# A change to a kernel

A Trainium2 kernel in Tile. Each change is traced through the code before it is run; then its result is given, and at the end why.

## The inputs

From the reference program:

~~~python
kernel_name = 'mk_prb_d4_jaxref_r8_74c107'
~~~

The reference program's inputs, by name, type and shape:

~~~text
L0_attn_x: float32 [16, 256, 128]
L0_attn_W_qkv: float32 [384, 128]
L0_attn_b_qkv: float32 [384]
L0_ffn_Wr: float32 [128, 8]
L0_ffn_W1: float32 [8, 128, 512]
L0_ffn_W2: float32 [8, 512, 128]
L1_attn_log_lambda_raw: float32 [128]
L1_attn_Wb: float32 [128, 128]
L1_attn_bb: float32 [128]
L1_attn_Wc: float32 [128, 128]
L1_attn_bc: float32 [128]
L1_attn_gamma: float32 [128]
L1_attn_beta: float32 [128]
L1_ffn_router_W: float32 [128, 15]
L1_ffn_router_b: float32 [15]
L1_ffn_sW1: float32 [128, 128]
L1_ffn_sb1: float32 [128]
L1_ffn_sW2: float32 [128, 128]
L1_ffn_sb2: float32 [128]
L1_ffn_eW1: float32 [15, 128, 128]
L1_ffn_eb1: float32 [15, 128]
L1_ffn_eW2: float32 [15, 128, 128]
L1_ffn_eb2: float32 [15, 128]
L2_attn_Wq: float32 [128, 128]
L2_attn_Wk: float32 [128, 128]
L2_attn_Wv: float32 [128, 128]
L2_ffn_Wr: float32 [128, 8]
L2_ffn_br: float32 [8]
L2_ffn_W1: float32 [8, 128, 512]
L2_ffn_b1: float32 [8, 512]
L2_ffn_W2: float32 [8, 512, 128]
L2_ffn_b2: float32 [8, 128]
L3_attn_W_attn: float32 [128, 384]
L3_attn_b_attn: float32 [384]
L3_attn_W_proj: float32 [128, 128]
L3_attn_b_proj: float32 [128]
L3_ffn_w_gate: int32 [384, 128]
L3_ffn_w_up: int32 [384, 128]
L3_ffn_w_down: int32 [128, 384]
~~~

## The kernel

This version passes the check below. Parts that the changes do not touch are left out, as marked.

~~~python
import heapq
import math
from contextlib import ExitStack
import numpy as np
import concourse.bass as bass
import concourse.bacc as bacc
import concourse.tile as tile
from concourse import mybir
from concourse.bass_utils import run_bass_kernel_spmd
from concourse.masks import make_identity
from concourse._compat import with_exitstack
F32 = mybir.dt.float32
# ... lines 13 to 18 left out
AX = mybir.AxisListType
PSUM = bass.MemoryType.PSUM
P = 128
T = 256
H = 16
D = 8
BT = 4
BLK = BT * P
# ... lines 27 to 29 left out
GROUPS = {0: (4, 4), 1: (2, 2, 2, 2), 2: (4, 4), 3: (2, 2, 2, 2)}
COLD = 1.08
# ... lines 32 to 34 left out
NOT_BEFORE = {"x": 8.0, "soon": 60.0, "later": 200.0}
EPS = 1e-5
NEG = -1e30
ROWS = ("b_v0", "b_c", "gamma", "b_v3", "b_proj", "b_router", "b_r2")
class Op:
    def __init__(self, engine, stage):
        self.engine, self.stage, self.calls = engine, stage, []
        self.cost, self.rest, self.sent, self.strips, self.steps = 0.0, 0.0, 0, {}, 0
        self.tiles, self.deps, self.users = {}, {}, []
def woven(a, b):
    calls = []
    for n in range(0, max(a.steps, b.steps), 2):
        for o in (a, b):
            calls += o.calls[n : min(n + 2, o.steps)]
    return calls + a.calls[a.steps :] + b.calls[b.steps :]
# ... lines 50 to 57 stand in the diff
        self.writes, self.reads, self.rings, self.ring_of = {}, {}, {}, {}
        self.stream, self.stage, self.task, self.tasks, self.banks = "", ("", 0), 0, {}, set()
    def tile(self, pool, shape, dtype, tag, bufs, name, in_turn=True, kept=None):
        self.count += 1
        if self.found is not None:
            slot = self.found[1].get(self.count, 0)
            if kept is not None:
                return kept[slot]
            return pool.tile(shape, dtype, tag=f"{tag}.{slot}", bufs=1, name=name)
        t = pool.tile(shape, dtype, tag=tag, bufs=bufs, name=name)
        if kept is not None:
            self.fills[t.tensor.name] = kept
        ring = self.rings.setdefault((id(pool), tag), {"n": bufs, "turns": {}})
        task = None
        if in_turn:
            task = self.tasks.setdefault(self.task, {"begun": False, "tiles": []})
            task["tiles"].append(t.tensor.name)
        self.ring_of[t.tensor.name] = (ring, ring["turns"].setdefault(self.stream, []), task, self.count)
        if bass.MemoryType.PSUM in str(t.space):
            self.banks.add(t.tensor.name)
        return t
# ... lines 79 to 86 left out
        for _ in steps:
            self.cut()
        self.cut()
    def note(self, op, ap, write, apart=False):
        name, space = ap.tensor.name, str(ap.space)
        for fill in self.fills.get(name, ()):
# ... lines 93 to 95 left out
        lo, hi = 0, 1 << 40
        if bass.MemoryType.PSUM not in space:
            dims, lo = [list(d) for d in ap.ap], ap.offset
# ... lines 99 to 101 left out
            hi = lo + sum((n - 1) * k for k, n in dims)
        writes, reads = self.writes.setdefault(name, []), self.reads.setdefault(name, [])
        for a, b, o, own in writes + (reads if write else []):
# ... lines 105 to 114 left out
    def add(self, engine, call, outs, ins, cost, sent=0, apart=(), strip=None):
        op = self.open
        if op is None or engine != "PE" or op.engine != "PE":
            op = self.open = Op(engine, self.stage)
            self.ops.append(op)
        op.calls.append(call)
        op.cost += cost
        op.sent += sent
        op.rest += cost if strip is None else 0.0
        if strip is not None:
            op.strips[strip] = True
            op.steps += 1
        if self.found is not None:
            return
        for x in ins:
            self.note(op, x, False)
        for x in outs:
            self.note(op, x, True)
        for x in apart:
            self.note(op, x, True, apart=True)
    def issue(self):
        if self.found is None:
            raise Found(self.order(), self.slots)
        for n, m in self.found[0]:
            for call in woven(self.ops[n], self.ops[m]) if m is not None else self.ops[n].calls:
                call()
    def order(self):
        uses, opener = {}, {}
        for n, o in enumerate(self.ops):
            o.n = n
            new = [t for t in o.tiles if t not in opener]
            for t in new:
                opener[t] = o
            for t in [t for t in o.tiles if t in self.banks]:
                a = opener[t]
                a.tiles.update((x, True) for x in new)
                a.deps.update((d, True) for d in o.deps if d.n < a.n)
        for ring in self.rings.values():
            ring.update(free=[(0.0, k) for k in range(ring["n"])], wait=[])
        for o in self.ops:
            o.users = []
        for o in self.ops:
            for d in o.deps:
                d.users.append(o)
# ... lines 159 to 165 stand in the diff
            o.key = (LATER * o.stage[1] - SOONER.get(o.stage[0], 0.0) - o.rank, n)
        soon, now, free, last, placed, slot_of = {}, {}, {}, {}, {}, {}
        line, wire, quartered = [], 0.0, False
        def later(o, t):
            o.ready = max(o.ready, t)
            heapq.heappush(soon.setdefault(o.engine, []), (o.ready, o.key, o))
            now.setdefault(o.engine, [])
            free.setdefault(o.engine, 0.0)
        def wake(ring, t):
            for o in ring["wait"]:
                later(o, t)
            ring["wait"] = []
        def room(o, others=()):
            gone = [y for *_, y in others]
            new = [self.ring_of[x] + (x,) for x in o.tiles if x not in placed and x not in gone]
            at = 0.0
            for g, turn, task, _, x in new:
                mine = [y for h, _, _, _, y in new if h is g]
                turn = [y for y in turn if y not in gone] if gone else turn
                held = task is not None and (x not in turn[: len(mine)] if task["begun"] else bool(turn))
                n = len(mine) + sum(h is g for h, *_ in others)
                if held or len(g["free"]) < n:
                    return g, 0.0, new
                at = max(at, sorted(g["free"])[n - 1][0])
            return None, at, new
        def take(o, new, t):
            for g, turn, task, count, x in new:
                if task is not None and not task["begun"]:
                    task["begun"] = True
                    for y in task["tiles"]:
                        self.ring_of[y][1].append(y)
                place = min(g["free"])
# ... lines 198 to 206 left out
        while True:
# ... lines 208 to 210 left out
            if e is None:
                break
            free[e] = t
# ... lines 214 to 218 left out
            if short is not None:
                short["wait"].append(o)
                continue
            if at > t:
                later(o, at)
                continue
            pair = None
            if o.strips:
                for item in sorted(now[e]):
                    p = item[1]
                    if p.strips and not pair and not any(x in o.strips for x in p.strips):
                        short, at, _ = room(p, new)
                        if short is None and at <= t:
                            pair = item
                            break
            take(o, new, t)
            cost = o.cost
            if pair:
                now[e].remove(pair)
                heapq.heapify(now[e])
# ... lines 239 to 251 stand in the diff
                    uses[x] -= 1
                    last[x] = max(last.get(x, 0.0), o.end)
                    if not uses[x]:
                        g = self.ring_of[x][0]
                        g["free"].append((last[x] + self.HOP, slot_of[x]))
# ... lines 257 to 263 stand in the diff
        self.line = line
        return [(o.n, p.n if p else None) for _, _, o, p in sorted(line, key=lambda x: x[:2])]
class Engine:
    def __init__(self, plan, name, real):
        self.plan, self.name, self.real = plan, name, real
    def __getattr__(self, method):
        real = getattr(self.real, method)
        def call(*args, **kw):
            isap = lambda x: hasattr(x, "tensor") and hasattr(x, "ap")
            given = list(args) + [kw[k] for k in kw]
            given += [x.ap for x in given if isinstance(x, bass.IndirectOffsetOnAxis)]
            aps = [x for x in given if isap(x)]
            out = kw["out"] if "out" in kw else args[0]
            ins = [x for x in aps if x is not out]
            size = lambda x: int(np.prod(x.shape[1:]))
            wide, sent, strip = max(size(x) for x in aps), 0, None
            if self.name == "PE":
                if method == "transpose":
                    cost = 0.13
# ... lines 283 to 289 stand in the diff
                        strip = args[1].offset // args[1].ap[0][0]
                    else:
# ... lines 292 to 305 stand in the diff
    first = sum(GROUPS[l][:g])
    return range(first, first + GROUPS[l][g])
def group_of(l, i):
    g = next(g for g in range(len(GROUPS[l])) if i in blocks_of(l, g))
    return g, i - blocks_of(l, g)[0]
def when(l, g):
    return blocks_of(l, g)[0] // 2
def head_of(m, j):
    return 8 * (m // 2) + 2 * j + m % 2
PERM = np.array([D * head_of(m, j) + d for m in range(4) for j in range(4) for d in range(D)])
def tables(nb):
    f = np.float32
    p = np.arange(P)
    inner = p % 32
    t = {}
    freqs = (f(1.0) / f(10000.0) ** (np.arange(0, D, 2, dtype=f) / f(D))).astype(f)
    ang = np.arange(T, dtype=f)[:, None] * freqs[None, :]
    pair = (p % D) // 2
    t["cos"] = np.cos(ang).astype(f)[:, pair].T
    t["sin"] = np.sin(ang).astype(f)[:, pair].T * np.where(p % 2 == 0, f(-1), f(1))[:, None]
    ang2 = np.arange(nb, dtype=f)[:, None] * freqs[None, :]
    which, sign = (p % D) % (D // 2), np.where(p % D < D // 2, f(1), f(-1))
# ... lines 328 to 348 stand in the diff
    at, n = {}, 0
    for k, v in t.items():
        at[k] = (n, n + v.shape[1])
        n += v.shape[1]
    return np.ascontiguousarray(np.concatenate(list(t.values()), 1), dtype=f), at, own
@with_exitstack
def four_layers(ctx: ExitStack, tc: tile.TileContext, a: dict, out: bass.AP, at: dict, found=None):
    nc = tc.nc
    plan = Plan(nc, found)
    V, S, G, PE, SP = (
        Engine(plan, *x)
        for x in (("DVE", nc.vector), ("ACT", nc.scalar), ("POOL", nc.gpsimd), ("PE", nc.tensor), ("SP", nc.sync))
    )
    N = a["x"].shape[0]
    NT = N // P
    NBLK = N // BLK
    CAP = max(math.ceil(N * 2 * 1.25 / E0), 1)
    class Pool:
        def __init__(self, name, bufs, in_turn=True, **kw):
            self.pool = ctx.enter_context(tc.tile_pool(name=name, bufs=bufs, **kw))
            self.bufs, self.in_turn = bufs, in_turn
        def tile(self, shape, dtype, tag, name, bufs=None, kept=None):
            return plan.tile(self.pool, shape, dtype, tag, bufs or self.bufs, name, self.in_turn, kept)
    const, wts = (Pool(n, 1, in_turn=False) for n in ("const", "wts"))
    work, small = Pool("work", 2), Pool("small", 3)
    ps = Pool("ps", 1, in_turn=False, space=PSUM)
    dram = Pool("dram", 2, in_turn=False, space=bass.MemoryType.DRAM)
    def two_banks(name):
        return ps.tile([P, 2, BLK], F32, tag="s", bufs=1, name=name)
    def one_bank(name):
        return ps.tile([P, BLK], F32, tag="o", bufs=6, name=name)
    def banks(name, n=2):
        return [one_bank(f"{name}_{k}") for k in range(n)]
# ... lines 382 to 386 left out
    def load(name, shape=None, src=None, dtype=F32, tag=None):
        src = a[name] if src is None else src
# ... lines 389 to 396 left out
    def c(name):
        return tab[:, at[name][0] : at[name][1]]
    cols = load("cols")
    rows_w = a["rows"].shape[1]
    rows_t = load("rows", (P, rows_w), a["rows"].partition_broadcast(P))
    row = {}
# ... lines 403 to 405 left out
        row[name] = rows_t[:, n : n + w]
# ... lines 407 to 417 left out
    wa3 = load("attn_3")
    wproj = load("proj_3")
    plan.now("")
    ident = const.tile([P, P], F32, tag="ident", name="ident")
    make_identity(nc, ident)
    ones = const.tile([P, P], F32, tag="ones", name="ones")
    V.memset(ones, 1.0)
    vaug = []
    for i in range(2):
        t = const.tile([P, BT, H // 2, 48], F32, tag=f"vaug{i}", name=f"vaug{i}")
        G.memset(t, 0.0)
        for k in range(2):
            G.memset(t[:, :, :, 32 * k + D : 32 * k + D + 1], 1.0)
        vaug.append(t)
    maxs = []
    for i in range(2):
        t = const.tile([P, 2, P], F32, tag=f"maxs{i}", name=f"maxs{i}")
        SP.dma_start(t, a["fixed"])
        maxs.append(t)
    def rounded(name):
        raw = work.tile(list(a[name].shape), F32, tag="e", bufs=4, name=f"{name}_raw")
        SP.dma_start(raw, a[name])
        t = const.tile(list(a[name].shape), F32R, tag=name, name=name)
        G.tensor_copy(t, raw)
# ... lines 442 to 450 stand in the diff
            SP.dma_start(src, a[name])
        half[name] = const.tile([P, P], BF16, tag=f"{name}16", name=f"{name}16")
        G.tensor_copy(half[name], src)
    plan.now("")
    def inverse_root(var, n, name):
        def thin(tag, dtype=F32):
            return small.tile([P, n], dtype, tag=tag, bufs=2, name=f"{tag}_{name}")
        ve, half, y, t = thin("nv"), thin("nh", I32), thin("ny"), thin("nt")
        V.tensor_scalar(ve, var, EPS, None, ALU.add)
        V.tensor_scalar(half, ve.bitcast(I32), 1, None, ALU.logical_shift_right)
        V.tensor_scalar(y.bitcast(I32), half, -1.0, float(0x5F3759DF), ALU.mult, ALU.add)
        for _ in range(3):
            V.scalar_tensor_tensor(t, y, -0.5, y, ALU.mult, ALU.mult)
            V.tensor_tensor(t, t, ve, ALU.mult)
            V.scalar_tensor_tensor(y, t, 1.5, y, ALU.add, ALU.mult)
        return y
    def moments(srcs, name):
        n = len(srcs) * BT
        mv = small.tile([P, n, 2], F32, tag="mv", name=f"mv_{name}")
        for i, src in enumerate(srcs):
            st = small.tile([P, BT, 6], F32, tag="bnst", name=f"bnst_{name}_{i}")
            for t in range(BT):
                V.bn_stats(st[:, t, :], src[:, t, :])
                V.bn_aggr(mv[:, i * BT + t, :], st[:, t, :])
        return mv, inverse_root(mv[:, :, 1], n, name)
    def normalize(srcs, dst_of, name):
        mv, rs = moments(srcs, name)
        off = small.tile([P, len(srcs) * BT], F32, tag="off", bufs=2, name=f"off_{name}")
        V.scalar_tensor_tensor(off, mv[:, :, 0], -1.0, rs, ALU.mult, ALU.mult)
        for i, src in enumerate(srcs):
            dst = dst_of(i)
            for t in range(BT):
                k = i * BT + t
                S.activation(dst[:, t, :], src[:, t, :], AF.Identity, bias=off[:, k : k + 1], scale=rs[:, k : k + 1])
# ... lines 485 to 495 left out
    def route(l, n, ne, k, lg, pick, gates, chosen=None):
        nm = f"{l}_{n}_{nc.next_id()}"
        def wide(tag):
            return small.tile([P, n, ne], F32, tag=tag, bufs=1, name=f"{tag}_{nm}")
        def thin(tag):
            return small.tile([P, n], F32, tag=tag, bufs=2, name=f"{tag}_{nm}")
# ... lines 502 to 536 left out
    def capacity(g):
        def wide(name):
            return work.tile([P, E0, NT], F32, tag="cap", bufs=3, name=name)
# ... lines 540 to 565 left out
        run, _ = ranks(cmp, E0, NT, "cap", "cap")
# ... lines 567 to 571 left out
    def ranks(m, ne, n, name, tag="rank"):
# ... lines 573 to 575 left out
        PE.matmul(sums[:, :w], ones, flat, start=True, stop=True)
        keep = keeps.get((ne, n))
        if keep is None:
            keep = keeps[ne, n] = const.tile([P, ne, n], F32, tag=f"keep{ne}_{n}", name=f"keep{ne}_{n}")
            V.memset(keep, 1.0)
            V.memset(keep[:, :, 0:1], 0.0)
        run = work.tile([P, ne, n], F32, tag=tag, bufs=3 if tag == "cap" else 1, name=f"rank_{name}")
        runf = run.rearrange("p e t -> p (e t)")
        V.tensor_tensor_scan(runf, keep.rearrange("p e t -> p (e t)"), sums[:, :w], 0.0, ALU.mult, ALU.add)
        counts = small.tile([P, ne], F32, tag="counts", bufs=2, name=f"counts_{name}")
        V.tensor_copy(counts, run[:, :, n - 1])
        V.tensor_tensor(runf, runf, sums[:, :w], ALU.subtract)
        own = one_bank(f"own_{name}")
        PE.matmul(own[:, :w], c("upper"), flat, start=True, stop=True)
        V.tensor_tensor(runf, runf, own[:, :w], ALU.add)
        return run, counts
    def per_choice(hot, x, ne, n, name):
        t = work.tile([P, n, ne], F32, tag="pick", bufs=1, name=f"pick_{name}")
        V.tensor_tensor(t, hot, x.rearrange("p e t -> p t e"), ALU.mult)
        got = small.tile([P, n], F32, tag="picked", bufs=6, name=f"picked_{name}")
        V.tensor_reduce(got, t, AX.X, ALU.add)
        return got
    def indices(n, tag, name, bufs):
        return small.tile([P, n], U32, tag=tag, bufs=bufs, name=name)
    def send(rows, at_, src, name):
        def call():
            x = nc.gpsimd.indirect_dma_start(
                out=rows[:, :], out_offset=bass.IndirectOffsetOnAxis(ap=at_, axis=0), in_=src, in_offset=None,
                bounds_check=rows.shape[0] - 1, oob_is_err=False,
# ... lines 605 to 611 stand in the diff
                k = n * BT + t
                send(rows, idx[:, k : k + 1], xn[l, i][:, t, :], name)
                yield
    def slots(name, rows, result, at_tile, w, nf, w1s, w2s, bias):
        xs = work.tile([P, BT, P], F32, tag="xs", bufs=2, name=f"xs_{name}")
        view = lambda d: d[at_tile * P : (at_tile + w) * P, :].rearrange("(t p) d -> p t d", p=P)
        SP.dma_start(xs[:, :w, :], view(rows))
        tr = one_bank(f"trs_{name}")
        for t in range(w):
            PE.transpose(tr[:, t * P : (t + 1) * P], xs[:, t, :], ident)
        xg = work.tile([P, BLK], F32, tag="xg", bufs=2, name=f"xg_{name}")
        S.copy(xg[:, : w * P], tr[:, : w * P])
        yield
        nb = -(-w * nf // BT)
        ph = banks(f"ph_{name}", nb)
        h = work.tile([P, 2, BLK], F32, tag="hT", bufs=3, name=f"h_{name}")
        in_bank = lambda c: slice(c % BT * P, (c % BT + 1) * P)
        part = lambda t, f: h[:, (t * nf + f) // BT, in_bank(t * nf + f)]
        for t in range(w):
            for f in range(nf):
                PE.matmul(
# ... lines 633 to 636 left out
            plan.cut()
        if bias is None:
# ... lines 639 to 669 left out
    def spread(l, i, src, name, inner):
        mem = dram.tile([P, 2, 2, BLK], F32, tag=name, name=f"{name}m_{l}_{i}")
        for rep in range(2):
            half_of = mem[:, rep, :, :] if inner else mem[:, :, rep, :]
            call = lambda half_of=half_of: nc.sync.dma_start(half_of, src.bitcast(F32))
            plan.add("SP", call, [], [src], 0.45, 8 * P * BLK, apart=[half_of])
        return mem.rearrange("(m d) a b t -> (d a b) m t", m=4)
    def fetch(l, b):
        fetched[l, b] = []
        for h in range(2):
            got = []
            for name, rows in zip("qk", qk[l, b // 2]):
                dst = work.tile([P, 2, T], F32R, tag=f"{name}x", bufs=4, name=f"{name}x_{l}_{b}{h}")
                at_ = b % 2 * T
# ... lines 684 to 687 left out
    def halves(l, i, s):
        return work.tile([P, 2, BLK], F32R, tag="half", bufs=1, name=f"half{s}_{l}_{i}")
    def queries_keys(l, i):
        got = []
        for s in range(2):
# ... lines 693 to 716 left out
            else:
# ... lines 718 to 720 left out
                for b in range(BLK // T):
                    k = slice(b * T, (b + 1) * T)
                    if l == 2:
                        turn = c("turn")[:, i * (BLK // T) + b : i * (BLK // T) + b + 1]
                        S.activation(x[:, 0, k], pq[:, k], AF.Copy, scale=turn)
                        V.scalar_tensor_tensor(
                            x[:, 1, k], pq[:, k], turn, x[:, 0, k].bitcast(F32), ALU.mult, ALU.subtract
                        )
                if l == 3:
                    bias = cols[:, 4 + s : 5 + s]
                    S.activation(x[:, 0, :], pq, AF.Identity, bias=bias)
                    V.scalar_tensor_tensor(
                        x[:, 1, :], pq, bias, x[:, 0, :].bitcast(F32), ALU.add, ALU.subtract
# ... lines 734 to 737 left out
    def values(l, i):
        w = {0: wa0[:, 4 * P : 5 * P], 2: wa2[:, 2 * P : 3 * P], 3: wa3[:, 2 * P : 3 * P]}[l]
        pv = one_bank(f"pv{l}_{i}")
        for t in range(BT):
            PE.matmul(pv[:, t * P : (t + 1) * P], xT[l, i][:, t * P : (t + 1) * P], w, start=True, stop=True)
        va = work.tile([P, BT, H // 2, 48], F32, tag="va", bufs=2, name=f"va_{l}_{i}", kept=vaug)
        for k in range(2):
            src = pv.rearrange("p (t h k d) -> p t h k d", t=BT, k=2, d=D)[:, :, :, k, :]
            dst = va[:, :, :, 32 * k : 32 * k + D]
            if l == 2:
                V.tensor_copy(dst, src)
            else:
                b = row[f"b_v{l}"].rearrange("p (h k d) -> p h k d", k=2, d=D)[:, :, k, :]
                V.tensor_tensor(dst, src, b.unsqueeze(1).to_broadcast([P, BT, H // 2, D]), ALU.add)
# ... lines 752 to 757 stand in the diff
            half["ident"], half[which].unsqueeze(1).to_broadcast([P, 2, P]), start=False, stop=True,
        )
    qk, vals, fetched, tops = {}, {}, {}, {}
    def strip(j):
        return slice(32 * j, 32 * j + 32)
    def front(l, b):
        nm = f"{l}_{b}"
        causal = l == 3
        mraw = small.tile([P, 4, 4, 2], F32, tag="mraw", bufs=2, name=f"mraw_{nm}")
        for m in range(4):
            h, g = divmod(m, 2)
# ... lines 769 to 797 stand in the diff
        raw = mraw.rearrange("p m j q -> p q j m")
        V.tensor_copy(parts[:, :, :, 0:8:2].bitcast(F32R), raw)
        V.tensor_tensor(parts[:, :, :, 1:8:2], raw, parts[:, :, :, 0:8:2], ALU.subtract)
        tr = one_bank(f"trm_{nm}")
        for q in range(2):
            PE.transpose(tr[:, q * P : (q + 1) * P], mx[:, q, :], ident)
        tops[l, b] = work.tile([P, T], F32R, tag="top", name=f"top_{nm}")
        S.copy(tops[l, b], tr[:, :T])
        yield
    def back(l, b):
        nm = f"{l}_{b}"
        i, bb = divmod(b, BLK // T)
        causal = l == 3
        top, va = tops[l, b], vals[l, i]
        w = P + T if causal else 2 * T
        av = one_bank(f"av_{nm}")
        es = {}
        def times_values(m):
            half, slot = divmod(m, 2)
            for k in range(2):
                w0 = P if causal and k else 0
                for j in range(4):
                    PE.matmul(
                        av[32 * j : 32 * j + 32, half * T + w0 : (half + 1) * T],
                        va[:, 2 * bb + k, 4 * half + j, 16 * slot : 16 * slot + 32],
# ... lines 823 to 825 left out
        for m in range(4):
            h, g = divmod(m, 2)
            qx, kx = fetched[l, b][h]
            for u in (1, 0):
                js = (2 * u, 2 * u + 1)
                s2 = banks(f"s2_{nm}_{m}{u}")
                for k in range(2):
                    lo, hi = k * T, w if k else T
                    for j in js:
                        PE.matmul(
                            s2[j % 2][:, lo:hi], kx[strip(j), g, k * P : (k + 1) * P],
                            qx[strip(j), g, T - (hi - lo) : T], start=k == 0, stop=False,
                        )
                if causal:
                    for k in range(2):
                        lo, hi = k * T, w if k else T
                        for j in js:
                            PE.matmul(
                                s2[j % 2][:, lo:hi], shift3[strip(j), m, k * P : (k + 1) * P],
                                top[strip(j), T - (hi - lo) :], start=False, stop=False,
                            )
                    for j in js:
                        hide_later(s2[j % 2], "laterT")
                else:
                    for j in js:
                        PE.matmul(
                            s2[j % 2].rearrange("p (k q) -> p k q", k=2), shift[strip(j), m, :],
                            top[strip(j), :].unsqueeze(1).to_broadcast([32, 2, T]), start=False, stop=True,
# ... lines 854 to 860 stand in the diff
        avs = work.tile([P, 2 * T], F32, tag="avs", bufs=1, name=f"avs_{nm}")
        S.copy(avs, av)
        tr = one_bank(f"tra_{nm}")
        for half in range(2):
            for q in range(2):
                PE.transpose(
                    tr[:, (2 * q + half) * P : (2 * q + half + 1) * P],
# ... lines 868 to 874 stand in the diff
            y.rearrange("p q (g s d) -> p (q g) s d", s=2, d=D), t4[:, :, :, 0:D],
            rc.to_broadcast([P, 16, 2, D]), ALU.mult,
        )
        xs = xb[i][:, 2 * bb : 2 * bb + 2, :]
        if not causal:
            V.tensor_tensor(xs, xs, y, ALU.add)
        else:
            tr = one_bank(f"try_{nm}")
            for q in range(2):
                PE.transpose(tr[:, q * P : (q + 1) * P], y[:, q, :], ident)
            yT = avs[:, :T]
            S.copy(yT, tr[:, :T])
            po = one_bank(f"poy_{nm}")
            for q in range(2):
                PE.matmul(po[:, q * P : (q + 1) * P], yT[:, q * P : (q + 1) * P], wproj, start=True, stop=True)
            V.tensor_tensor(xs, xs, po[:, :T].rearrange("p (q d) -> p q d", q=2), ALU.add)
        yield
    def logits_of(l, i, w, ne, po, at_tile):
        for t in range(BT):
            k = at_tile + t
            PE.matmul(po[:, k * ne : (k + 1) * ne], xT[l, i][:, t * P : (t + 1) * P], w, start=True, stop=True)
    def gates_T(l, i, g, ne):
        tr = one_bank(f"trg{l}_{i}")
        for t in range(BT):
            PE.transpose(tr[:ne, t * P : (t + 1) * P], g[:, t, :], ident)
        gT = work.tile([ne, BLK], F32, tag="gT", bufs=1, name=f"gT{l}_{i}")
# ... lines 901 to 914 left out
    tiles, rows, results, tables = {}, {}, {}, {}
    gates, chosen, backs, ks, whose = {}, {}, {}, {}, {}
    for l, (ne, nk, _) in SORTED.items():
        for g in range(len(GROUPS[l])):
            tiles[l, g] = (GROUPS[l][g] * BLK * nk - ne) // P + ne
            shape = [tiles[l, g] * P, P]
            results[l, g] = dram.tile(shape, F32, tag=f"result{l}{g}", bufs=1, name=f"result{l}{g}")
            tables.setdefault(blocks_of(l, g)[0], []).append((l, g))
    for i, of_ in tables.items():
        n = max(tiles[x] for x in of_)
        table = dram.tile([n * P, P], F32, tag=f"rows{i}", bufs=1, name=f"rows{i}")
        first = tiles[of_[0]]
        plan.now("" if i == 0 else "soon" if of_[0][0] == 0 else "later")
        empty(table[0 : first * P, :])
        plan.now("later")
        if first < n:
            empty(table[first * P : n * P, :])
        for l, g in of_:
            rows[l, g] = table[0 : tiles[l, g] * P, :]
    plan.now("")
    def alike(l, g):
        return GROUPS[l].count(GROUPS[l][g])
    def choices(l, g):
        ne, nk, _ = SORTED[l]
        n = GROUPS[l][g] * BT
        chosen[l, g] = [
            small.tile([P, n, ne], BF16, tag=f"hot{l}{k}_{n}", bufs=alike(l, g), name=f"hot{l}{k}_{g}")
            for k in range(nk)
        ]
    def route_0(g):
        n = GROUPS[0][g] * BT
        lgs = work.tile([P, n, E0], F32, tag=f"lg0_{n}", bufs=alike(0, g), name=f"lgs0_{g}")
        for j, i in enumerate(blocks_of(0, g)):
            pre_norm(0, i)
            lg = one_bank(f"lg0_{i}")
            logits_of(0, i, wr0, E0, lg, 0)
            V.tensor_copy(
                lgs[:, j * BT : (j + 1) * BT, :], lg[:, : BT * E0].rearrange("p (t e) -> p t e", e=E0)
            )
            yield
        choices(0, g)
        first = blocks_of(0, g)[0] * BT
# ... lines 957 to 972 stand in the diff
    S.activation(lam[:, 0:1], cols[:, 6:7], AF.Exp, scale=-1.0)
    V.tensor_scalar(lam[:, 0:1], lam[:, 0:1], 1.0, None, ALU.add)
    V.reciprocal(lam[:, 0:1], lam[:, 0:1])
    V.tensor_scalar(lam[:, 1:2], lam[:, 0:1], -1.0, 1.0, ALU.mult, ALU.add)
    V.tensor_tensor(lam[:, 2:3], lam[:, 1:2], cols[:, 7:8], ALU.mult)
    def gates_at(l, i):
        g, k = group_of(l, i)
        return gates[l, g][:, k * BT : (k + 1) * BT, :]
    def new_group(l, g):
        ne, _, _ = SORTED[l]
        n = GROUPS[l][g] * BT
        gates[l, g] = small.tile([P, n, ne], F32, tag=f"gates{l}_{n}", bufs=alike(l, g), name=f"gates{l}_{g}")
        choices(l, g)
    def route_later(l, g, w, bias):
        ne, nk, _ = SORTED[l]
        n = GROUPS[l][g] * BT
        new_group(l, g)
        lgs = small.tile([P, n, ne], F32, tag=f"lgs{l}_{n}", bufs=2, name=f"lgs{l}_{g}")
        for k, i in enumerate(blocks_of(l, g)):
# ... lines 992 to 994 left out
            V.tensor_tensor(
                lgs[:, k * BT : (k + 1) * BT, :], lg[:, : BT * ne].rearrange("p (t e) -> p t e", e=ne),
                bias.unsqueeze(1).to_broadcast([P, BT, ne]), ALU.add,
# ... lines 998 to 1005 left out
        S.activation(v, pb, AF.Identity, bias=lam[:, 2:3], scale=lam[:, 1:2])
# ... lines 1007 to 1035 left out
        S.activation(h, ph, AF.Relu, bias=cols[:, 8:9])
# ... lines 1037 to 1057 left out
    def sort(l, g):
        ne, nk, _ = SORTED[l]
        n = GROUPS[l][g] * BT
        nm = f"l{l}_{g}"
# ... lines 1062 to 1068 left out
        def per_expert(tag, dtype=F32):
            return small.tile([P, ne], dtype, tag=tag, bufs=2, name=f"{tag}_{nm}")
# ... lines 1071 to 1087 left out
            past, c("tiles")[:, :nt].unsqueeze(2).to_broadcast([P, nt, ne]),
            ends.unsqueeze(1).to_broadcast([P, nt, ne]), ALU.is_ge,
        )
        of = small.tile([P, nt], F32, tag=f"of{l}_{n}", bufs=1, name=f"of_{nm}")
        V.tensor_reduce(of, past, AX.X, ALU.add)
        whose[l, g] = indices(nt, f"whose{l}_{n}", f"whose_{nm}", alike(l, g))
        V.tensor_scalar(whose[l, g], of, float(ne - 1), float(P), ALU.min, ALU.mult)
        yield
        for j, i in enumerate(blocks_of(l, g)):
            for back in backs[l, g]:
                yield from scatter(
                    rows[l, g], back[:, j * BT : (j + 1) * BT], l, [i], f"to{l}{g}"
                )
    def gates_of(l, g):
        ne, nk, _ = SORTED[l]
        n = GROUPS[l][g] * BT
        ks[l, g] = []
        for k, hot in enumerate(chosen[l, g]):
            gate = small.tile([P, n], F32, tag=f"gate{l}{k}_{n}", bufs=alike(l, g), name=f"gate{l}{k}_{g}")
            got = per_choice(hot, gates[l, g].rearrange("p t e -> p e t"), ne, n, f"g{l}{k}_{g}")
            V.tensor_copy(gate, got)
            ks[l, g].append((backs[l, g][k], gate))
        yield
    def some_tiles(l, g, j):
        _, _, nf = SORTED[l]
        table = a[f"experts_{l}"]
        wide = table.shape[1]
        each = nf * P
        n = min(at_once(l), tiles[l, g] - j)
        ws = []
        for k in range(n):
# ... lines 1119 to 1126 stand in the diff
            [w[:, 2 * each :] for w in ws] if wide > 2 * each else None,
        )
    def at_once(l):
        return 2 if SORTED[l][2] > 1 else BT
    def sorted_experts(l, g):
        for j in range(0, tiles[l, g], at_once(l)):
            plan.run(some_tiles(l, g, j), "ffn", f"ffn{l}", when(l, g))
    def combine_sorted(l, i):
        g, k = group_of(l, i)
        at_ = k * BT
        yield from combine(
            i, results[l, g],
            lambda t: [(b[:, at_ + t : at_ + t + 1], w[:, at_ + t : at_ + t + 1]) for b, w in ks[l, g]],
# ... lines 1140 to 1142 left out
    def weights_3():
        raw = expert_weights("w3_raw")[:, : 2 * HID].bitcast(I32)
        SP.dma_start(raw, a["ffn_3"][:, : 2 * HID])
# ... lines 1146 to 1148 left out
        SP.dma_start(w3[1].bitcast(I32), a["ffn_3"][:, 2 * HID :])
# ... lines 1150 to 1156 left out
    def ffn_3(i):
        both = work.tile([P, 2, BLK], F32R, tag="we", bufs=4, name=f"x3_{i}")
        hi, lo = both[:, 0, :], both[:, 1, :]
# ... lines 1160 to 1247 left out
    for _, n, g, l in wave:
# ... lines 1249 to 1298 left out
def kernel(**inputs):
    inputs = {n: np.asarray(x) for n, x in inputs.items()}
    shape = inputs["L0_attn_x"].shape
    at = tables(shape[0])[1]
    arrays = {f"in_{n}": x for n, x in layout(inputs).items()}
    def build(found=None):
        nc = bacc.Bacc("TRN2", target_bir_lowering=False, num_devices=1)
        args = {
# ... lines 1307 to 1320 left out
~~~

## The check

Each version is built for the chip and then run in the instruction-level simulator with its race detector on. The run must end, and the outputs must be finite and agree with the reference within bounds. A version can fail by a data race, a semaphore race, a deadlock, NaN or inf, wrong values, a read of memory that it has not written, or a refusal by the build. The simulator fills memory that was never written with NaN and refuses most reads of bytes that still belong to an earlier tile. Tile gives a tile its slot at its first write; tiles of one tag take their slots in the order in which the code first writes them, while other ready work may be reordered; a deadlock over slots is found when the kernel is built.

## Change 1, to the kernel above

~~~diff
--- before.py
+++ after.py
@@ -50,8 +50,8 @@
 class Found(Exception):
     pass
 class Plan:
-    HOP, DMA, RATE = 0.06, 2.0, 250e3
-    LATE = 0.25
+    HOP, DMA, RATE = 0.045, 2.0, 250e3
+    LATE = {"PE": 0.25, "DVE": 0.085, "ACT": 0.12, "POOL": 0.06}
     def __init__(self, nc, found=None):
         self.nc, self.ops, self.open, self.found = nc, [], None, found
         self.slots, self.count, self.fills = {}, 0, {}
@@ -159,7 +159,7 @@
             for t in o.tiles:
                 uses[t] = uses.get(t, 0) + 1
             o.left, o.ready = len(o.deps), NOT_BEFORE.get(o.stage[0], 0.0)
-        late = lambda o: self.DMA + o.sent / self.RATE if o.sent else self.LATE if o.engine == "PE" else 0.0
+        late = lambda o: self.DMA + o.sent / self.RATE if o.sent else self.LATE.get(o.engine, 0.0)
         for n, o in enumerate(reversed(self.ops)):
             o.rank = o.cost + late(o) + max((u.rank + self.HOP for u in o.users), default=0.0)
         for n, o in enumerate(self.ops):
@@ -239,13 +239,13 @@
                 pair = pair[1]
                 take(pair, room(pair)[2], t)
                 both = [(x.cost - x.rest, x.rest) for x in (o, pair)]
-                cost = max(x for x, _ in both) + max(sum(x for _, x in both) - 0.24 * COLD, 0.0)
+                cost = max(x for x, _ in both) + max(sum(x for _, x in both) - 0.16 * COLD, 0.0)
             if e == "PE" and quartered != bool(o.strips):
-                cost, quartered = cost + 0.15 * COLD, bool(o.strips)
+                cost, quartered = cost + 0.13 * COLD, bool(o.strips)
             free[e] = t + cost
             line.append((t, len(line), o, pair))
             for o in (o, pair) if pair else (o,):
-                o.end = free[e] + (self.LATE if e == "PE" else 0.0)
+                o.end = free[e] + (0.0 if o.sent else self.LATE.get(e, 0.0))
                 if o.sent:
                     wire = o.end = max(wire, o.end + self.DMA) + o.sent / self.RATE
                 for x in o.tiles:
@@ -257,7 +257,7 @@
                         wake(g, last[x] + self.HOP)
                 for u in o.users:
                     u.left -= 1
-                    u.ready = max(u.ready, free[e] if u.engine == e and not o.sent else o.end + self.HOP)
+                    u.ready = max(u.ready, free[e] if u.engine == e == "PE" else o.end + self.HOP)
                     if not u.left:
                         later(u, u.ready)
         assert sum(2 if x[3] else 1 for x in line) == len(self.ops), "the rings are too short for this order"
@@ -283,7 +283,7 @@
                 elif args[1].dtype == F32:
                     cost = max(size(args[2]) / 600, 0.22) / (4 if out.shape[0] == 32 else 1)
                 elif args[1].dtype == BF16:
-                    cost = size(args[2]) / 2400 + 0.12
+                    cost = size(args[2]) / 2400 + 0.09
                 else:
                     cost = max(size(args[2]), T) / 4800
                     if args[1].shape[0] < P:
@@ -292,14 +292,19 @@
                         cost *= 2.0
                 cost *= COLD
             elif method.endswith("dma_start"):
-                cost = 1.28 if self.name == "POOL" else 0.45
+                cost = 1.25 if self.name == "POOL" else 0.45
                 sent = 4 * min(int(np.prod(x.shape)) for x in (out, kw.get("in_", out) if kw else args[1]))
             else:
                 more = method in ("scalar_tensor_tensor", "tensor_scalar", "activation")
                 cost = 0.06 if more and wide >= P else 0.0
                 if method == "tensor_tensor_scan":
                     cost += wide / 960
-                cost += {"DVE": 0.15 + wide / 960, "ACT": 0.18 + wide / 1230, "POOL": 0.2 + wide / 475}[self.name]
+                if self.name == "DVE":
+                    cost += 0.065 + wide / 960
+                elif self.name == "ACT":
+                    cost = 0.06 + wide / 1230 + (0.09 if len(ins) > 1 else 0.0)
+                else:
+                    cost = 0.14 + wide / 475 if len(ins) > 1 else 0.05 + wide / 1090
             self.plan.add(self.name, lambda: real(*args, **kw), [out], ins, cost, sent, strip=strip)
         return call
 def blocks_of(l, g):
@@ -328,21 +333,20 @@
     t["turn"] = (np.cos(ang2).astype(f)[:, which] + np.sin(ang2).astype(f)[:, which] * sign).T
     shift = np.stack([-((inner == 2 * m) | (inner == 2 * m + 1)).astype(f) for m in range(4)], 1)
     own = {"shift": np.repeat(shift[:, :, None], P, 2)}
-    place = np.stack([((inner == 8 + 2 * m) | (inner == 9 + 2 * m)).astype(f) for m in range(4)], 1)
+    place = np.stack([(inner == 8 + 2 * m).astype(f) for m in range(4)], 1)
     keys = np.arange(T, dtype=f)
     own["shift3"] = shift[:, :, None] + place[:, :, None] * keys
-    m, j = np.meshgrid(np.arange(4), np.arange(4), indexing="ij")
-    slope = (0.5 ** (head_of(m, j) + 1.0) * math.sqrt(D)).astype(f)
-    hi = (slope.view(np.uint32) + np.uint32(0x800) & np.uint32(0xFFFFF000)).view(f)
-    fixed = np.zeros((4, 32), f)
-    fixed[:, 8:16:2] = hi.T
-    fixed[:, 9:16:2] = (slope - hi).T
-    own["fixed"] = np.broadcast_to(np.tile(fixed.reshape(1, 1, P), (1, 2, 1)), (P, 2, P))
-    own["slopes"] = np.broadcast_to(fixed.reshape(P, 1), (P, P))
-    own["later"] = np.where(p[None, :] > p[:, None], f(NEG), f(0))
-    own["laterT"] = own["later"].T
+    m, j, _ = np.meshgrid(np.arange(4), np.arange(4), np.arange(D), indexing="ij")
+    unit = (2.0 ** (head_of(m, j) + 1.0) / math.sqrt(D)).astype(f).reshape(P)
+    t["unit"] = unit[:, None]
+    own["unit"] = np.broadcast_to(unit, (P, P))
+    one = ((8 <= inner) & (inner < 16) & (inner % 2 == 0)).astype(f)
+    own["fixed"] = np.broadcast_to(one, (P, 2, P))
+    own["laterT"] = np.where(p[None, :] < p[:, None], f(NEG), f(0))
+    later = np.where(p[None, :] > p[:, None], f(NEG), f(0))
+    own["places"] = np.concatenate([p + later, np.broadcast_to(p, (P, P)), P + p + later], 1).astype(f)
     t["place"] = p[:, None].astype(f)
-    t["tiles"] = np.broadcast_to(np.arange(64, dtype=f), (P, 64))
+    t["tiles"] = np.broadcast_to(np.arange(40, dtype=f), (P, 40))
     t["upper"] = (p[:, None] < p[None, :]).astype(f)
     t["pick8"] = np.broadcast_to(np.arange(E0, 0, -1, dtype=f), (P, E0))
     t["pick15"] = np.broadcast_to(np.arange(E1, 0, -1, dtype=f), (P, E1))
@@ -442,9 +446,15 @@
         return t
     shift = rounded("shift")
     plan.now("later")
-    shift3, slopes = rounded("shift3"), rounded("slopes")
+    shift3 = rounded("shift3")
+    places = const.tile([P, P + T], F32, tag="places", name="places")
+    SP.dma_start(places, a["places"])
+    unit = work.tile([P, P], F32, tag="e", bufs=4, name="unit_raw")
+    SP.dma_start(unit, a["unit"])
+    G.tensor_tensor(wa3[:, :P], wa3[:, :P], unit, ALU.mult)
+    G.tensor_tensor(cols[:, 4:5], cols[:, 4:5], c("unit"), ALU.mult)
     half = {}
-    for name in ("ident", "later", "laterT"):
+    for name in ("ident", "laterT"):
         src = ident
         if name in a:
             src = work.tile([P, P], F32, tag="e", bufs=4, name=f"{name}_raw")
@@ -605,7 +615,7 @@
             )
             tc.add_to_no_dep_group(name, x.ins)
             tc.declare_no_dep(x.ins, group=name, reason="no row is written twice")
-        plan.add("POOL", call, [], [at_, src], 1.28, 4 * P * P, apart=[rows])
+        plan.add("POOL", call, [], [at_, src], 1.25, 4 * P * P, apart=[rows])
     def scatter(rows, idx, l, blks, name):
         for n, i in enumerate(blks):
             for t in range(BT):
@@ -752,6 +762,11 @@
         vals[l, i] = va
         yield
     scale = 1.0 / math.sqrt(D)
+    def largest(s, lo, hi, to):
+        s, bias = s[:, lo:hi], places[:, lo:hi]
+        def call():
+            nc.vector.tensor_tensor_reduce(s, s, bias, 1.0, -3e38, ALU.add, ALU.max, to)
+        plan.add("DVE", call, [s, to], [s, bias], 0.19 + (hi - lo) / 960)
     def hide_later(s, which):
         PE.matmul(
             s.rearrange("p (g k) -> p g k", g=2)[:, :, 0:P],
@@ -769,29 +784,27 @@
             qx, kx = fetched[l, b][h]
             for u in range(2):
                 js = (2 * u, 2 * u + 1)
-                s1 = two_banks(f"s1_{nm}_{m}{u}")
+                alone = causal and u == 0
+                if alone:
+                    s1 = banks(f"s1_{nm}_{m}{u}")
+                else:
+                    both = two_banks(f"s1_{nm}_{m}{u}")
+                    s1 = [both[:, k, :] for k in range(2)]
                 for q in range(2):
                     lo, w = (q * P, P if q == 0 else T) if causal else (q * T, T)
                     for j in js:
                         PE.matmul(
-                            s1[:, j % 2, lo : lo + w], qx[strip(j), g, q * P : (q + 1) * P],
-                            kx[strip(j), g, :w], start=not causal or q == 0, stop=not causal,
+                            s1[j % 2][:, lo : lo + w], qx[strip(j), g, q * P : (q + 1) * P],
+                            kx[strip(j), g, :w], start=True, stop=True,
                         )
                 if causal:
-                    for lo, w in ((0, P), (P, T)):
-                        for j in js:
-                            PE.matmul(
-                                s1[:, j % 2, lo : lo + w], slopes[strip(j), :], shift3[strip(j), m, 0:w],
-                                start=False, stop=False,
-                            )
                     for j in js:
-                        hide_later(s1[:, j % 2, :], "later")
-                to = mraw[:, m, 2 * u : 2 * u + 2, :]
-                if causal:
-                    for q, (lo, hi) in enumerate(((0, P), (P, P + T))):
-                        V.tensor_reduce(to[:, :, q], s1[:, :, lo:hi], AX.X, ALU.max)
+                        for q, (lo, hi) in enumerate(((0, P), (P, P + T))):
+                            largest(s1[j % 2], lo, hi, mraw[:, m, j, q : q + 1])
                 else:
-                    V.tensor_reduce(to, s1.rearrange("p j (q k) -> p j q k", q=2), AX.X, ALU.max)
+                    V.tensor_reduce(
+                        mraw[:, m, 2 * u : 2 * u + 2, :], both.rearrange("p j (q k) -> p j q k", q=2), AX.X, ALU.max
+                    )
                 yield
         mx = work.tile([P, 2, P], F32, tag="mx2", bufs=2, name=f"maxs_{nm}", kept=maxs)
         parts = mx.rearrange("p q (j r) -> p q j r", r=32)
@@ -854,7 +867,8 @@
                         )
                 e = es[m, u] = work.tile([P, 2, 2 * T], F32, tag="e", bufs=4, name=f"e_{nm}_{m}{u}")
                 for k in range(2):
-                    S.activation(e[:, k, :w], s2[k][:, :w], AF.Exp, scale=scale)
+                    by = 0.5 ** (head_of(m, js[k]) + 1.0) if causal else scale
+                    S.activation(e[:, k, :w], s2[k][:, :w], AF.Exp, scale=by)
                 yield
             times_values(m)
             yield
@@ -868,7 +882,7 @@
                     avs[:, half * T + q * P : half * T + (q + 1) * P], ident,
                 )
         t4 = tr.rearrange("p (g s r) -> p g s r", s=2, r=16)
-        rc = small.tile([P, 16, 2, 1], F32, tag="rc", name=f"rc_{nm}")
+        rc = small.tile([P, 16, 2, 1], F32, tag="rc", bufs=2, name=f"rc_{nm}")
         V.reciprocal(rc, t4[:, :, :, D : D + 1])
         y = work.tile([P, 2, P], F32, tag="y", bufs=1, name=f"y_{nm}")
         V.tensor_tensor(
@@ -957,16 +971,11 @@
         gates[0, g] = g0[:, first : first + n, :]
         route(0, n, E0, 2, lgs, c("pick8"), gates[0, g], chosen[0, g])
         yield
-    def fetch_rows(dsts, table, at_):
+    def fetch_rows(dst, table, at_):
         def call():
-            _, firsts = nc.values_load_multi_w_load_instructions(
-                at_, engines=[mybir.EngineType.SP], min_val=0, max_val=table.shape[0] - P,
-                skip_runtime_bounds_check_because="the row is that of an expert, bounded where it is computed",
-            )
-            for dst, first in zip(dsts, firsts):
-                nc.sync.dma_start(dst, table[bass.ds(first, P), :])
-        n = len(dsts)
-        plan.add("SP", call, dsts, [at_, table], 0.5 + 0.5 * n, n * 4 * P * table.shape[1])
+            row = nc.sync.value_load(at_, min_val=0, max_val=table.shape[0] - P)
+            nc.sync.dma_start(dst, table[bass.ds(row, P), :])
+        plan.add("SP", call, [dst], [at_, table], 1.15, 4 * P * table.shape[1])
     def expert_weights(name):
         return work.tile([P, 2 * FF + FF // P], F32, tag="we", bufs=4, name=name)
     lam = const.tile([P, 3], F32, tag="lam", name="lam")
@@ -1119,8 +1128,8 @@
             if nf > 1 or k == 0:
                 w = expert_weights(f"we{l}_{g}_{j + k}")
             lo = 0 if nf > 1 else k * wide
+            fetch_rows(w[:, lo : lo + wide], table, whose[l, g][0:1, j + k : j + k + 1])
             ws.append(w[:, lo : lo + wide])
-        fetch_rows(ws, table, whose[l, g][0:1, j : j + n])
         yield from slots(
             f"{l}_{g}_{j}", rows[l, g], results[l, g], j, n, nf, [w[:, 0:each] for w in ws],
             [w[:, each : 2 * each] for w in ws],
~~~

### Trace

1. The hunks in order.
 - `Plan` constants and `late`: `HOP`, `LATE` (now a dict by engine); model numbers only.
 - `order()`: pairing credit, switch cost, `o.end`, `u.ready`. These alter the issue order.
 - `Engine` costs for BF16, POOL DMA, DVE, ACT and POOL.
 - `tables`: `place`, `unit`, `fixed`, `laterT`, `places`; `tiles` goes from 64 to 40 columns; `slopes` and `later` go.
 - Constants: const tile `places` [128, 384] F32, `unit` in tag `e`, and POOL multiplies on `wa3[:, :P]` and `cols[:, 4:5]`.
 - `send` cost.
 - `largest`: a new DVE instruction over PSUM `s`, SBUF `places` and `mraw`.
 - `front`: when causal and u = 0, two `o` banks in place of the `s` pair; slope and mask matmuls removed.
 - `back`: the Exp scale is per head; `rc` has two buffers.
 - `fetch_rows`: one `value_load` and one DMA per tile; `some_tiles` calls it per k.

2. Planner types. Does a use of the dict remain as a number? The printed uses are `self.LATE.get(o.engine, 0.0)` and `self.LATE.get(e, 0.0)`, with SP falling to 0.0. For a DMA, `o.end` starts at `free[e]` and is then replaced by the wire formula. `u.engine == e == "PE"` chains correctly. A user on DVE after DVE becomes ready at `o.end + HOP`. Only times move: an op is queued only when `u.left` reaches 0, so no dependency is dropped. Lines 198 to 218 are partly left out. Semaphores come from Tile for whatever order is issued.

3. Cost code. With DVE, `cost` is added to; with ACT it is set afresh; with POOL it depends on `len(ins)`. `G.memset` has no inputs and takes the else branch. All numbers are finite and positive, so the heap works.

4. Arithmetic of the causal scores. The old bias was slope·sqrt(D)·key, with Exp scale 1/sqrt(D), giving 0.5^(h+1)·key. The new score is q·unit·k + key with unit = 2^(h+1)/sqrt(D), and Exp scale `0.5 ** (head_of(m, js[k]) + 1.0)`. The product is qk/sqrt(8) + 0.5^(h+1)·key, so the two agree. Head 15 has unit 65536/2.828, about 23170, which float32 holds at the same relative precision.

5. Is `unit` in the order of the query columns? `meshgrid(4, 4, D, indexing="ij")` reshaped to P runs m, j, d, the same nesting as `PERM`. `spread` uses `"(m d) a b t -> (d a b) m t"`: row 32m + 8j + d goes to partition 32j + 4d + (a, b), so strip j, index m holds head (m, j). Column 0 of `wa3` and row 0 of `cols[:, 4:5]` are both m = 0, j = 0. The bias for s = 0 is `cols[:, 4 + s : 5 + s]`, scaled by the same unit; key column 5 is untouched. The hi and lo parts are both formed from the scaled pq + bias, so the split stays exact.

6. The fixed rows in `top`. `one` is 1 at inner 8, 10, 12, 14; `place` is 1 at inner = 8 + 2m. For m = 3 that is row 14. `shift3` row 14 holds key 0..255, and rows 6 and 7 hold −1 for the hi and lo max. The matmul therefore adds key − max. Integers below 256 survive F32R rounding. The odd rows of 8..15 have zero in `top` and zero in `shift3`. The front max includes the same key, so the shift matches.

7. `places` columns. 0..127: key plus NEG where key > query, for q = 0. 128..255: keys 0..127 for q = 1, unmasked. 256..383: 128 + key with the mask. `largest` slices (0, 128) and (128, 384), the same ranges the score matmuls write (lo = 0, w = 128; lo = 128, w = 256). Nothing unwritten is read. `laterT` is NEG where column < partition, identical to the old transpose; `hide_later` in `back` finds `half["laterT"]`, and the only caller with "later" was removed.

8. PSUM flags. Both q matmuls now carry `start=True` in one bank. By the Trainium skill's PSUM page, a first matmul clears bits over the bank but not data. Does q = 1 destroy q = 0's columns? Its clear leaves columns 0..127 as data, and nothing accumulates in this bank afterwards, since the slope and mask matmuls are gone. This closes.

9. Legality of `nc.vector.tensor_tensor_reduce(s, s, bias, 1.0, -3e38, ALU.add, ALU.max, to)`. One input is PSUM and one SBUF; the PSUM page allows VectorE at most one PSUM tensor input. The output is 4-byte F32 in PSUM, written in place over the same elements with equal steps. `to` is [128, 1] of `mraw`. -3e38 is inside float32. The builder's signature is not shown; the argument order reads as scale, initial value, two operators, accumulator. The planner gets `[s, to]` as outputs and `[s, bias]` as inputs, and the closure binds local sliced names, so no loop variable leaks.

10. All of `mraw`. For each m: j = 0, 1 from u = 0 and j = 2, 3 from u = 1, with q = 0, 1 each. That makes 4·4·2 = 32 columns, all written before `V.tensor_copy(..., raw)`. `s1[j % 2]` picks bank 0 for even j, whether from `banks` or `both[:, k, :]`. `both` exists in the non-causal branch because `alone` needs `causal`.

11. Banks and slots. `o` has 6 and `s` has 2, still 8 in all. For u = 0 a front op takes two `o` banks and four DVE reads free them; these reads depend only on that PE op and on `places`. Each op claims its banks together through `room`. The same pattern of two banks already serves `s2`. A cycle is not visible; the planner's assert cannot be evaluated by hand.

12. Writers before readers. `places` is filled by SP before any `largest`. `unit` raw is loaded before the POOL multiplies; `wa3`, `cols` and the table are loaded earlier in code, and queries of layer 3 come later, so dependencies order them. `c("unit")` is [P, 1], matching `cols[:, 4:5]`. POOL touches only SBUF. Whether `a` receives "unit" and "places" rests on lines left out.

13. `tiles` with 40 columns. For layer 0, (4·512·2 − 8)//128 + 8 = 31 + 8 = 39, which fits. For layer 1 with 15 experts and three choices, (3072 − 15)//128 + 15 = 38. The `SORTED` values are left out, so layer 2 is open; 40 covers the largest printed case.

14. `fetch_rows`. The register loads from `whose[0:1, j+k]`, whose value is min(of, ne−1)·128, within `table.shape[0] - P`. The DMA fills `w[:, lo:lo+wide]`; for nf = 1, k = 0..3 are disjoint ranges of one tile. For nf > 1 two `we` slots are now claimed by two ops rather than one; turns within a task keep them in sequence with four slots, and consumption needs only those two. `dst` is a parameter, so the closure is safe. The matmul readers follow in the code.

15. Space. `places` adds 1536 B per partition. Removed: `slopes` 512, bf16 `later` 256, table 92 net, `rc` 128. Growth is 548 B. The total cannot be formed. `rc` with two buffers is consumed by the multiply directly after it.

16. Weighing. No certain fault is found. The riskiest new access is the in-place `largest` on PSUM; it is closed by its declared outputs `[s, to]`, its single PSUM input and the column match in step 7. The remaining risks are the unseen `SORTED` sizes, the planner's ring assert and the builder's view of the new calls. The forecast is a pass.

Verdict before the run: it passes the check (chance of passing: 77 in 100).

### Result

The version passed the check.

## Why change 1 passed

A near version produced NaN or inf:

~~~text
NonfiniteError: dt.float32@s2_3_0_01_0_4028_set:[[512, 128], [1, 384]]_acted has 215 nonfinite elements, 0.4374186197916667%
~~~

From that version to this one (the hunks that bear on the fault; 10 others are left out):

~~~diff
--- before.py
+++ after.py
@@ -332,13 +337,15 @@
     keys = np.arange(T, dtype=f)
     own["shift3"] = shift[:, :, None] + place[:, :, None] * keys
-    own["fixed"] = np.broadcast_to(((8 <= inner) & (inner < 16) & (inner % 2 == 0)).astype(f), (P, 2, P))
     m, j, _ = np.meshgrid(np.arange(4), np.arange(4), np.arange(D), indexing="ij")
     unit = (2.0 ** (head_of(m, j) + 1.0) / math.sqrt(D)).astype(f).reshape(P)
     t["unit"] = unit[:, None]
     own["unit"] = np.broadcast_to(unit, (P, P))
+    one = ((8 <= inner) & (inner < 16) & (inner % 2 == 0)).astype(f)
+    own["fixed"] = np.broadcast_to(one, (P, 2, P))
+    own["laterT"] = np.where(p[None, :] < p[:, None], f(NEG), f(0))
     later = np.where(p[None, :] > p[:, None], f(NEG), f(0))
     own["places"] = np.concatenate([p + later, np.broadcast_to(p, (P, P)), P + p + later], 1).astype(f)
     t["place"] = p[:, None].astype(f)
-    t["tiles"] = np.broadcast_to(np.arange(64, dtype=f), (P, 64))
+    t["tiles"] = np.broadcast_to(np.arange(40, dtype=f), (P, 40))
     t["upper"] = (p[:, None] < p[None, :]).astype(f)
     t["pick8"] = np.broadcast_to(np.arange(E0, 0, -1, dtype=f), (P, E0))
@@ -447,4 +454,12 @@
     G.tensor_tensor(wa3[:, :P], wa3[:, :P], unit, ALU.mult)
     G.tensor_tensor(cols[:, 4:5], cols[:, 4:5], c("unit"), ALU.mult)
+    half = {}
+    for name in ("ident", "laterT"):
+        src = ident
+        if name in a:
+            src = work.tile([P, P], F32, tag="e", bufs=4, name=f"{name}_raw")
+            SP.dma_start(src, a[name])
+        half[name] = const.tile([P, P], BF16, tag=f"{name}16", name=f"{name}16")
+        G.tensor_copy(half[name], src)
     plan.now("")
     def inverse_root(var, n, name):
@@ -749,17 +764,13 @@
     scale = 1.0 / math.sqrt(D)
     def largest(s, lo, hi, to):
-        s = s[:, lo:hi]
-        bias = places[:, lo:hi]
+        s, bias = s[:, lo:hi], places[:, lo:hi]
         def call():
             nc.vector.tensor_tensor_reduce(s, s, bias, 1.0, -3e38, ALU.add, ALU.max, to)
-        plan.add("DVE", call, [s, to], [s, bias], 0.24 + (hi - lo) / 960)
-    def hide_later(e):
-        e = e.rearrange("p k (g q) -> p (k g) q", q=T)[:, :, :P]
-        def call():
-            nc.gpsimd.affine_select(
-                out=e, in_=e, compare_op=ALU.is_ge, fill=0.0, base=0, pattern=[[0, 4], [1, P]],
-                channel_multiplier=-1,
-            )
-        plan.add("POOL", call, [e], [e], 0.2 + 4 * P / 1170)
+        plan.add("DVE", call, [s, to], [s, bias], 0.19 + (hi - lo) / 960)
+    def hide_later(s, which):
+        PE.matmul(
+            s.rearrange("p (g k) -> p g k", g=2)[:, :, 0:P],
+            half["ident"], half[which].unsqueeze(1).to_broadcast([P, 2, P]), start=False, stop=True,
+        )
     qk, vals, fetched, tops = {}, {}, {}, {}
     def strip(j):
@@ -844,6 +856,8 @@
                             PE.matmul(
                                 s2[j % 2][:, lo:hi], shift3[strip(j), m, k * P : (k + 1) * P],
-                                top[strip(j), T - (hi - lo) :], start=False, stop=k == 1,
+                                top[strip(j), T - (hi - lo) :], start=False, stop=False,
                             )
+                    for j in js:
+                        hide_later(s2[j % 2], "laterT")
                 else:
                     for j in js:
@@ -856,6 +870,4 @@
                     by = 0.5 ** (head_of(m, js[k]) + 1.0) if causal else scale
                     S.activation(e[:, k, :w], s2[k][:, :w], AF.Exp, scale=by)
-                if causal:
-                    hide_later(e)
                 yield
             times_values(m)
~~~

The causal part of `back` was the easiest place to break. Its shift, `top`, is built from a maximum over visible keys only, because `largest` adds `places`, which holds NEG for later keys. A later key's score can therefore lie far above the shift, so it must be hidden before the exponential. `hide_later(s2[j % 2], "laterT")` does this: a matmul with `start=False` adds NEG to the scores. `S.activation(e[:, k, :w], s2[k][:, :w], AF.Exp, scale=by)` then gives about 0; even head 15's scale of 0.5^16 leaves about -1.5e25.

The near version ended the accumulation of the scores at the shift matmuls with `stop=k == 1`, ran Exp on unmasked scores, and only then called `hide_later(e)`, a Pool select with `fill=0.0`. Its message names the activated `s2_3_0_01_0`, with 215 of 128·384 = 49152 elements nonfinite (0.437%). That is layer 3, m = 0, u = 1, bank 0, hence head 4 and scale 1/32. The place term of a later key lies above that of the query's own key, which the maximum covers, by at most 127/32, about 4, so the overflow likely comes mainly from query-key products of later keys. The rule follows from the code: a shift bounds only what its maximum covered. The simulator reports the nonfinite activation result before the select can overwrite it.

On a chip. No chip run of this version is shown, and a pass in the simulator leaves that open.

The trace in hindsight. The forecast was right. Steps 6 and 7 come nearest: the shift includes the key, `laterT` keeps its values, and `back` still calls `hide_later`. No step says that the mask must come before Exp because the maximum leaves out later keys, and step 16 ranks the in-place `largest` first, which the near version also has.

Step 11 is false in "depend only on that PE op and on `places`": the reads also write `mraw`, two buffers, so they need its slot.

The pass settles the doubts on `tensor_tensor_reduce`'s arguments (step 9), the ring assert (11), the "unit" and "places" inputs (12), table width (13) and space (15). Steps 9, 12 and 13 rested on a guess or left-out lines.

To carry over. When a causal softmax takes its shift from a masked maximum, check that later keys are masked before the exponential: zeroing them afterwards leaves the exponential free to overflow on scores the shift does not bound.
